# A change to a kernel

A Trainium2 kernel in raw Bass. Each change is traced through the code before it is run; then its result is given, and at the end why.

## The inputs

From the reference program:

~~~python
kernel_name = 'mk_seq_preln_d1_jaxref_r8_ea6a46'
_drawn_inputs = setup_inputs
def setup_inputs(seed: int=0):
    np.random.seed(seed)
    _w = jnp.asarray
    def _L0_attn_setup():
        import jax, jax.numpy as jnp
        import numpy as np
        NQ, NKV, HD, SW = (32, 8, 64, 64)
        QM = NQ // NKV
        def _rope_tables(L):
            inv_freq = (1.0 / 1024.0) ** jnp.linspace(0.0, 1.0, HD // 4)
            inv_freq = jnp.concatenate([inv_freq, jnp.zeros(HD // 4)])
            theta = jnp.arange(L, dtype=jnp.float32)[:, None] * inv_freq[None, :]
            return (jnp.cos(theta), jnp.sin(theta))
        def _apply_rope(x, cos, sin):
            x1, x2 = jnp.split(x, 2, axis=-1)
            return jnp.concatenate([x1 * cos + x2 * sin, -x1 * sin + x2 * cos], axis=-1)
        key = jax.random.key(seed)
        k1, k2, k3 = jax.random.split(key, 3)
        B, L, D = (1, 256, 256)
        x = jax.random.normal(k1, (B, L, D), jnp.float32)
        W_qkv = jax.random.normal(k2, (D, (NQ + 2 * NKV) * HD), jnp.float32) * 0.02
        W_out = jax.random.normal(k3, (NQ * HD, D), jnp.float32) * 0.02
        s = jnp.zeros((1, NKV, QM), jnp.float32)
        return {'x': x, 'W_qkv': W_qkv, 'W_out': W_out, 's': s}
    _L0_attn_in = _L0_attn_setup()
    def _L0_ffn_setup():
        import math
        import jax, jax.numpy as jnp
        import numpy as np
        NUM_EXPERTS = 8
        TOP_K = 2
        CAP_FACTOR = 1.25
        D_MODEL = 256
        D_HIDDEN = 1024
        B, S = (4, 256)
        key = jax.random.key(seed)
        ks = jax.random.split(key, 6)
        x = jax.random.normal(ks[0], (B, S, D_MODEL), dtype=jnp.float32)
        gating_w = jax.random.normal(ks[1], (D_MODEL, NUM_EXPERTS), dtype=jnp.float32) * (1.0 / math.sqrt(D_MODEL))
        w1 = jax.random.normal(ks[2], (NUM_EXPERTS, D_MODEL, D_HIDDEN), dtype=jnp.float32) * (1.0 / math.sqrt(D_MODEL))
        b1 = jnp.zeros((NUM_EXPERTS, D_HIDDEN), dtype=jnp.float32)
        w2 = jax.random.normal(ks[3], (NUM_EXPERTS, D_HIDDEN, D_MODEL), dtype=jnp.float32) * (1.0 / math.sqrt(D_HIDDEN))
        b2 = jnp.zeros((NUM_EXPERTS, D_MODEL), dtype=jnp.float32)
        return {'x': x, 'gating_w': gating_w, 'w1': w1, 'b1': b1, 'w2': w2, 'b2': b2}
    _L0_ffn_in = _L0_ffn_setup()
    _d = {'L0_attn_x': _L0_attn_in['x'], 'L0_attn_W_qkv': _L0_attn_in['W_qkv'], 'L0_attn_W_out': _L0_attn_in['W_out'], 'L0_attn_s': _L0_attn_in['s'], 'L0_ffn_gating_w': _L0_ffn_in['gating_w'], 'L0_ffn_w1': _L0_ffn_in['w1'], 'L0_ffn_b1': _L0_ffn_in['b1'], 'L0_ffn_w2': _L0_ffn_in['w2'], 'L0_ffn_b2': _L0_ffn_in['b2']}
    _x0 = _d['L0_attn_x']
    _d['L0_attn_x'] = jax.random.normal(jax.random.fold_in(jax.random.key(seed), 1), (4, 512, 256), dtype=_x0.dtype)
    del _x0
    return _d
def setup_inputs(seed=0):
    import zlib
    import numpy as np
    out = dict(_drawn_inputs(seed))
    spreads = {'L0_attn_s': (0.0, 0.1), 'L0_ffn_b1': (0.0, 0.1), 'L0_ffn_b2': (0.0, 0.1)}
    factors = {}
    for name, (base, spread) in spreads.items():
        noise = np.random.default_rng([zlib.crc32(name.encode()), seed]).standard_normal(out[name].shape)
        drawn = base * np.exp(spread * noise) if base else spread * noise
        out[name] = jnp.asarray(drawn.astype(out[name].dtype))
    for name, factor in factors.items():
        out[name] = (out[name] * factor).astype(out[name].dtype)
    return out
~~~

## The kernel

This version passes the check below. Parts that the changes do not touch are left out, as marked.

~~~python
from contextlib import ExitStack
import concourse.bass as bass
from concourse import mybir
from concourse.alu_op_type import AluOpType as ALU
F32 = mybir.dt.float32
F32R = mybir.dt.float32r
U32 = mybir.dt.uint32
ACT = mybir.ActivationFunctionType
AX = mybir.AxisListType.X
P = 128
B, L, D = 4, 512, 256
T = B * L
TILES = T // P
TPB = L // P
KC = D // P
NKV, QM, HD = 8, 4, 64
NQ = NKV * QM
GROUPS = B * NKV
BAND = 64
GW = QM * HD + 2 * HD
RH = HD // 4
PAIRS = QM // 2
UNITS = QM * TPB
E, HID, CAP, TOPK = 8, 1024, 640, 2
HC = HID // P
SLOTT = CAP // P
HALF = CAP // 2
EPS = 1e-5
SCALE = HD ** -0.5
MASKED = -3.0e38
NOWHERE = 1.0e6
ROW = D + 1 + E
RING = 6
BLK = 32
QUADS = P // BLK
BLOCKS = L // BLK
KV, Q01, Q23 = 0, 1, 2
CHUNKS = 3
def moe_layer(nc, x, w_qkv, w_out, sink, gate_w, w1, b1, w2, b2, rope, out):
    ctx = ExitStack()
    with ctx:
        slot_rows = nc.dram_tensor("slot_rows", (E * CAP, ROW), F32, kind="Internal").ap()
        v_rows = nc.dram_tensor("v_rows", (P, TPB * HD), F32, kind="Internal").ap()
        recip_rows = nc.dram_tensor("recip_rows", (P, BLK), F32, kind="Internal").ap()
        def sem(name):
            return ctx.enter_context(nc.semaphore(name))
        def sb(name, shape, dt=F32, c=ctx):
            return c.enter_context(nc.sbuf_tensor(name, shape, dt))
        banks = [ctx.enter_context(nc.psum_tensor(f"bank{i}", [P, 512], F32)) for i in range(8)]
        FFN2 = banks[3:8]
        PV, SCORE, PROJ = banks[0:4], banks[4:7], banks[7]
        SCORE_OF = [(1, 2), (0, 1), (2, 0), (1, 2), (0, 1), (2, 0), (1, 2), (1, 0)]
        LN_TILES = TILES - TPB
        x_sb = sb("x_sb", [P, TILES, D])
        identity = sb("identity", [P, P])
        stats = sb("stats", [P, LN_TILES, 6])
        mean_var = sb("mean_var", [P, LN_TILES, 2])
        var_eps = sb("var_eps", [P, LN_TILES])
        std = sb("std", [P, LN_TILES])
        rstd0 = sb("rstd0", [P, LN_TILES])
# ... lines 61 to 66 left out
        x2T = sb("x2T", [P, TPB * KC, P])
# ... lines 68 to 90 left out
        s_const = sem("s_const")
        s_x_in = [None] + [sem(f"s_x_in{b}") for b in range(1, B)]
        s_w_in = [sem(f"s_w_in{i}") for i in range(2)]
        s_w_hi = sem("s_w_hi")
        s_w_lo = sem("s_w_lo")
        s_v_out = sem("s_v_out")
        s_v_in = [sem(f"s_v_in{i}") for i in range(2)]
        s_recip_out = sem("s_recip_out")
        s_recip_in = sem("s_recip_in")
        s_wo_in = sem("s_wo_in")
        s_sink_in = sem("s_sink_in")
        s_small_in = sem("s_small_in")
        s_gate_in = sem("s_gate_in")
        s_bias_in = sem("s_bias_in")
        s_pool = sem("s_pool")
        s_pool2 = sem("s_pool2")
        s_ln = sem("s_ln")
        s_sink = sem("s_sink")
        s_denom = sem("s_denom")
        s_place = sem("s_place")
        s_route = sem("s_route")
        s_top = sem("s_top")
        s_var = sem("s_var")
        s_std = sem("s_std")
        s_log = sem("s_log")
        s_norm = sem("s_norm")
        s_norm_turned = sem("s_norm_turned")
        s_xT_hi = sem("s_xT_hi")
        s_xT_lo = sem("s_xT_lo")
        s_late = sem("s_late")
        s_turn = sem("s_turn")
# ... lines 122 to 147 left out
        s_zero_rows = sem("s_zero_rows")
# ... lines 149 to 198 left out
        wo_sb = sb("wo_sb", [P, NKV * 2, D], c=actx)
        xcur = [sb(f"xcur{i}", [P, 2, KC, L], F32R, c=actx) for i in range(2)]
        MASK_W = 2 * L - P
# ... lines 202 to 217 left out
        sink_exp = sb("sink_exp", [P, UNITS], c=actx)
# ... lines 219 to 223 left out
        ones, before = recip_wide[:, 0, 0:P], heads_sb[:, 0, 0:P]
# ... lines 225 to 245 left out
        AHEAD = {
# ... lines 247 to 249 left out
        def start_ahead(eng, name):
            for s in AHEAD[name]:
                eng.sem_inc(s, 1)
        def later(n):
            return not isinstance(n, int) or n > 0
        x_rows = x.rearrange("b (t p) d -> p (b t) d", p=P)
        out_rows = out.rearrange("b (t p) d -> p (b t) d", p=P)
        out_tokens = out.rearrange("b l d -> (b l) d")
        PROJ_PAIR_AT = {-16: 0, -14: 1}
        PROJ_AT = {-6: Q23}
        CHUNK_OUT_AT = {-14: (KV, Q01), -5: (Q23,)}
        TURN_V_AT, V_NEXT_AT = -8, -7
        ROT_AT = {1: Q23, -12: KV, -11: Q01}
        SPLIT_AT = -10
        PV_AT, at = {}, 0
        for n, blocks in [(20, 5), (22, 5), (24, 6)]:
            PV_AT[n] = range(at, at + blocks)
            at += blocks
        SINK_AT, DENOM_AT, RECIP_AT = 15, 16, 17
        HEADS_AT = 25
        Y_AT = {28: 0, 30: 1}
        Y_FIRST_OUT_AT, Y_OUT_AT, RESIDUAL_AT = 30, 31, 34
        ODD_ORDER = (1, 0)
        LAST_RESIDUAL_AT = {29: 0, 31: 1}
        def head_tile(n):
            return 2 * (n // 8) + n % 2, n // 2 % TPB
# ... lines 276 to 287 left out
                    if 0 <= done < B - 1:
                        route((g % NKV) * UNITS + n, done, False)
                    ahead(g * UNITS + n)
            for r in range(ROUTE_STEPS):
                route(r, B - 1, True)
        STATS_AT = {16 + 5: 1, 16 + 6: 3, 16 + 7: 0, 16 + 8: 2}
        VAR_AT, STD_AT, RSTD_AT = 16 + 10, 16 + 11, 16 + 12
        TURN_X_AT = 34
        X2T_AT = {35: (0, 1)}
        NORM2_AT = {37: 0, 38: 1, 40: 2, 42: 3}
        IDS_AT = 41
        LOGITS_AT, CENTRE_AT = 50, 51
        TOP_AT, SHIFT_AT, INDEX_AT, ONEHOT_AT, CHOSEN_AT = 52, 53, 53, 54, 55
        GATE_EXP_AT, GATE_SUM_AT, GATES_AT, TOP_SUM_AT, WEIGHTS_AT = 56, 57, 58, 59, 60
        COUNT_AT = 66
        PLACE_AT, PICK_AT, SLOT_AT, INDICES_AT = 67, 68, 69, 70
        SCATTER_AT = {75: 0, 76: 1, 78: 2, 91: 3, 92: 4, 94: 5, 107: 6, 108: 7}
        ROUTE_STEPS = 112
        def mean_part_of(eng):
            return eng.tensor_tensor(mean_part[:, :, :], mean_var[:, 0:TPB, 0].unsqueeze(2).broadcast_to([P, TPB, E]),
                                     gate_cols[:, :].unsqueeze(1).broadcast_to([P, TPB, E]), ALU.mult)
        def scale_logits(eng):
            return eng.tensor_tensor(logits[:, :, :], logits[:, :, :],
                                     rstd[:, 0:TPB].unsqueeze(2).broadcast_to([P, TPB, E]), ALU.mult)
        def shift_logits(eng):
            return eng.tensor_tensor(gates[:, :, :], logits[:, :, :],
                                     top_val[:, :, 0].unsqueeze(2).broadcast_to([P, TPB, E]), ALU.subtract)
        def mark_chosen(eng):
            return eng.tensor_tensor(chosen[:, :, :], onehot[:, :, 0, :],
                                     onehot[:, :, 1, :], ALU.add)
        def scale_gates(eng):
            return eng.tensor_tensor(gates[:, :, :], gates[:, :, :],
                                     gate_sum[:, :].unsqueeze(2).broadcast_to([P, TPB, E]), ALU.mult)
        def gates_of_chosen(eng):
            return eng.tensor_tensor(top_gates[:, :, :], gates[:, :, :], chosen[:, :, :].bitcast(F32), ALU.mult)
        def weights_of(eng):
            return eng.tensor_tensor(xn2[:, :, D + 1:ROW], gates[:, :, :],
                                     top_sum[:, :].unsqueeze(2).broadcast_to([P, TPB, E]), ALU.mult)
        def pick(eng):
            return eng.tensor_tensor(picked[:, :, :, :], onehot[:, :, :, :],
                                     prefix[:, :, :].unsqueeze(2).broadcast_to([P, TPB, TOPK, E]), ALU.mult)
        LATE_STATS_AT = {(b - 1) * UNITS + 3 + 2 * t: (b - 1) * TPB + t for b in range(1, B) for t in range(TPB)}
        LATE_VAR_AT, LATE_STD_AT, LATE_RSTD_AT = 2 * UNITS + 10, 2 * UNITS + 10, 2 * UNITS + 11
        LATE_PERIODS = [3, 4, 5, 6, 7, 8, 12, 13, 15, 16, 20, 21]
        LATE_NORM_AT = {p * UNITS + 2: i for i, p in enumerate(LATE_PERIODS)}
        LATE_TURN_AT = {p * UNITS + 4: i for i, p in enumerate(LATE_PERIODS)}
        LATE_HI_AT = {p * UNITS + 6: i for i, p in enumerate(LATE_PERIODS)}
        LATE_LO_AT = {p * UNITS + 7: i for i, p in enumerate(LATE_PERIODS)}
        def xT_part(n, part):
            b, t = divmod(n, TPB)
            return xcur[b % 2][:, part, :, t * P:(t + 1) * P]
        NORM_BANKS = banks[0:4]
        def norm_bank(n):
            return NORM_BANKS[n] if n < TPB else PROJ
        def chunk_bank(c):
            return PV[3] if c == KV else PROJ
        def turned_bank(half, last):
            return PV[2 + half] if last else PV[1 + half]
        def count_bank(last):
            return PV[3] if last else PV[1]
        def chunk_cols(c):
            return slice(QM * HD, GW) if c == KV else slice((c - Q01) * P, (c - Q01) * P + P)
        block = ctx.enter_context(nc.Block())
        @block.sync
        def _(sp):
            for t in range(TPB):
                sp.dma_start(x_sb[:, t, :], x_rows[:, t, :]).then_inc(s_tile_in[t], 16)
            QW, KW = NQ * HD, NKV * HD
            w_rows = w_qkv.rearrange("(c p) n -> p c n", p=P)
            def load_w(g, j):
                if later(g - 1):
                    sp.wait_ge(s_w_lo, g - 1)
                k = g % NKV
                sp.dma_start(w_raw[j][:, :, 0:QM * HD],
                             w_rows[:, :, bass.ds(k * (QM * HD), QM * HD)]).then_inc(s_w_in[j], 16)
                sp.dma_start(w_raw[j][:, :, QM * HD:QM * HD + HD],
                             w_rows[:, :, bass.ds(k * HD + QW, HD)]).then_inc(s_w_in[j], 16)
                sp.dma_start(w_raw[j][:, :, QM * HD + HD:GW],
                             w_rows[:, :, bass.ds(k * HD + (QW + KW), HD)]).then_inc(s_w_in[j], 16)
            def swap_halves(g, c):
                q = g * CHUNKS + c
                sp.wait_ge(s_chunk_out, q + 1)
                for base in (0,) if c == KV else (0, HD):
                    for to, of in ((0, HD // 2), (HD // 2, 0)):
                        sp.dma_start(swap_sb[c][base + to:base + to + RH, :],
                                     chunk_sb[c][base + of:base + of + RH, :]).then_inc(s_swapped[c], 16)
            def k_twice(g, j):
                sp.wait_ge(s_rot, g * CHUNKS + 1)
                sp.dma_start(qk_st[j][HD:P, PAIRS, :], qk_st[j][0:HD, PAIRS, :]).then_inc(s_k_twice, 16)
            def v_out(g):
                sp.wait_ge(s_v_next, g + 1)
                if g > 0:
                    sp.wait_ge(s_v_in[(g - 1) % 2], ((g - 1) // 2 + 1) * (16 * QUADS))
                sp.dma_start(v_rows, v_next[:, :, :].rearrange("p t d -> p (t d)")).then_inc(s_v_out, 16)
            def v_in(g, j):
                sp.wait_ge(s_v_out, g * 16 + 16)
                if later(g - 1):
                    sp.wait_ge(s_pv, g - 1 + 1)
                for a in range(QUADS):
                    sp.dma_start(v_quads[j][a * BLK:(a + 1) * BLK, :, :],
                                 v_rows.rearrange("(c j) n -> j c n", j=BLK)).then_inc(s_v_in[j], 16)
            def load_x(b):
                sp.dma_start(x_sb[:, b * TPB:(b + 1) * TPB, :],
                             x_rows[:, b * TPB:(b + 1) * TPB, :]).then_inc(s_x_in[b], 16)
            def load_wo(k):
                for p in range(PAIRS):
                    sp.dma_start(wo_sb[p * HD:(p + 1) * HD, 2 * k:2 * k + 2, :],
                                 w_out.rearrange("(k m d) n -> d k m n", m=QM, d=HD)[:, k, 2 * p:2 * p + 2, :]
                                 ).then_inc(s_wo_in, 16)
            def recip_out(g):
                sp.wait_ge(s_recip, g + 1)
                if g > 0:
                    sp.wait_ge(s_recip_in, g * 32)
                sp.dma_start(recip_rows, recip_t[:, :]).then_inc(s_recip_out, 16)
            def recip_spread(g):
                sp.wait_ge(s_recip_out, g * 16 + 16)
                if later(2 * g):
                    sp.wait_ge(s_heads, 2 * g + 1)
                for p in range(PAIRS):
                    sp.dma_start(recip_wide[p * HD:(p + 1) * HD, :, :].rearrange("p a (c i) -> p a c i", i=BLK),
                                 recip_rows.rearrange("(x a c) i -> x a c i", x=1, a=QUADS)[:, :, p * 8:p * 8 + 8, :]
                                 .broadcast_to([HD, QUADS, 8, BLK])).then_inc(s_recip_in, 16)
            load_w(0, 0)
            sp.dma_start(rope_sb[:, :, :], rope).then_inc(s_small_in, 16)
            sp.dma_start(sink_all[:, :], sink.rearrange("a k m -> a (k m)").partition_broadcast(P)
                         .rearrange("p a n -> p (a n)")).then_inc(s_sink_in, 16)
            sp.dma_start(gate_sb[:, :, :], gate_w.rearrange("(c p) e -> p c e", p=P)).then_inc(s_gate_in, 16)
            load_w(1, 1)
            v_out(0)
            v_in(0, 0)
            swap_halves(0, Q23)
            load_x(1)
            load_w(2, 0)
            def zero_rows(e):
                sp.dma_start(slot_rows[e * CAP:(e + 1) * CAP, :].rearrange("(p j) d -> p j d", p=P),
                             x2T[:, 0:KC + 1, :].rearrange("p c d -> p (c d)")[:, 0:ROW].unsqueeze(1)
                             .broadcast_to([P, CAP // P, ROW])).then_inc(s_zero_rows, 16)
            def out_init(b):
                sp.wait_ge(s_residual, (b + 1) * 2 * NKV)
                sp.dma_start(out_rows[:, b * TPB:(b + 1) * TPB, :],
                             x_sb[:, b * TPB:(b + 1) * TPB, :]).then_inc(s_out_init, 16)
            for g in range(GROUPS - 1):
                if g > 0:
# ... lines 431 to 434 left out
                k_twice(g + 1, (g + 1) % 2)
                if g + 3 < GROUPS:
                    load_w(g + 3, (g + 3) % 2)
                v_out(g + 1)
                v_in(g + 1, (g + 1) % 2)
                swap_halves(g + 1, Q23)
                if g < NKV:
                    load_wo(g)
                if g + 2 < B:
                    load_x(g + 2)
                if g < E:
                    zero_rows(g)
                if g % NKV == 1 and g > NKV:
                    out_init(g // NKV - 1)
            sp.wait_ge(s_proj, GROUPS * CHUNKS)
            sp.dma_start(w1_raw[:, :, :], w1[0].rearrange("(c p) n -> p c n", p=P)).then_inc(s_w1_in, 16)
            sp.dma_start(w2_raw[:, :, :], w2[0].rearrange("(c p) n -> p c n", p=P)).then_inc(s_w2_in, 16)
            recip_out(GROUPS - 2)
# ... lines 453 to 461 left out
            def slots_in(e):
                if e > 1:
                    sp.wait_ge(s_added, (e - 1) * SLOTT * 16)
                sp.dma_start(slots[e % 2][:, :, :], slot_rows[e * CAP:(e + 1) * CAP, :]
                             .rearrange("(p j) d -> p j d", j=SLOTT)).then_inc(s_slots_in[e % 2], 16)
# ... lines 467 to 477 left out
        def _(pool):
            steps = [0]
            def own(ins):
                steps[0] += 1
                ins.then_inc(s_pool, 1)
                pool.wait_ge(s_pool, steps[0])
            own(nc.gpsimd.memset(identity[:, :], 0.0))
            nc.gpsimd.affine_select(out=identity[:, :], in_=identity[:, :], compare_op=ALU.not_equal, fill=1.0,
                                    base=0, pattern=[[-1, P]], channel_multiplier=1).then_inc(s_const, 1)
            for buf in swap_sb:
                nc.gpsimd.memset(buf[:, :], 0.0)
            own(nc.gpsimd.memset(x2T[:, 0:KC + 1, :], 0.0))
            nc.gpsimd.memset(x2T[:, KC, 0:1].bitcast(U32), int(NOWHERE)).then_inc(s_const, 1)
            def split(g, j, half):
                pool.wait_ge(s_w_in[j], half * 48 + 48)
                if later(g - 1):
                    pool.wait_ge(s_proj, (g - 1) * CHUNKS)
                nc.gpsimd.tensor_copy(w_hi[j][:, :, :], w_raw[j][:, :, :]).then_inc(s_w_hi, 1)
                pool.wait_ge(s_w_hi, g + 1)
                if g == 0:
                    pool.wait_ge(s_norm, TPB)
                nc.gpsimd.tensor_tensor(w_lo[j][:, :, :], w_raw[j][:, :, :], w_hi[j][:, :, :].bitcast(F32),
                                        ALU.subtract).then_inc(s_w_lo, 1)
            pool.wait_ge(s_const, 2)
            for a in range(QUADS):
                own(nc.gpsimd.iota(mask[a * BLK:(a + 1) * BLK, :].rearrange("p (t c j) -> p t c j", c=QUADS, j=BLK),
# ... lines 504 to 515 left out
            pool.wait_ge(s_pool2, 3)
            nc.gpsimd.tensor_copy(before_r[:, :], before[:, :]).then_inc(s_const, 1)
            split(0, 0, 0)
            before_group = steps[0]
            ROT_STEPS = 2
            def rotate(g, j, c):
                q = g * CHUNKS + c
                rows = slice(0, HD) if c == KV else slice(0, P)
                pool.wait_ge(s_chunk_out, q + 1)
                pool.wait_ge(s_swapped[c], g * 32 if c == KV else g * 64 if c == Q01 else (g + 1) * 64)
                if c == KV and g > 1:
                    pool.wait_ge(s_scores, (g - 1) * UNITS)
# ... lines 528 to 532 left out
                if q == Q23:
                    pool.wait_ge(s_rot, Q23)
                nc.gpsimd.tensor_tensor(qk_st[j][rows, PAIRS if c == KV else c - Q01, :], straight, swapped,
                                        ALU.add).then_inc(s_rot, 1)
            pool.wait_ge(s_small_in, 16)
            def pool_step(n, g, j):
# ... lines 539 to 543 left out
                if n == SINK_AT:
                    pool.wait_ge(s_neg_max, g * UNITS + UNITS)
                    nc.gpsimd.tensor_tensor(
                        sink_arg[:, :].rearrange("p (c t h) -> p c t h", c=PAIRS, h=2),
                        neg_max[j][:, :].rearrange("p (c t h) -> p c t h", c=PAIRS, h=2),
                        sink_all[:, (g % NKV) * QM:(g % NKV + 1) * QM].rearrange("p (c h) -> p c h", h=2).unsqueeze(2)
                        .broadcast_to([P, PAIRS, TPB, 2]), ALU.add).then_inc(s_sink_arg, 1)
                if n == DENOM_AT:
                    pool.wait_ge(s_probs, g * UNITS + UNITS)
                    pool.wait_ge(s_sink_exp, g + 1)
                    if later(g):
                        pool.wait_ge(s_recip, g)
                    nc.gpsimd.tensor_tensor(denom[:, :], sums[j][:, :], sink_exp[:, :], ALU.add).then_inc(s_denom, 1)
                if n == RESIDUAL_AT and g < GROUPS - 1:
                    for i, odd in enumerate(ODD_ORDER):
# ... lines 559 to 564 left out
            def pool_route(r, b, last):
# ... lines 566 to 570 left out
                if r in SCATTER_AT:
                    c = SCATTER_AT[r]
                    if c == 0:
                        pool.wait_ge(s_routed, b + 1)
                        pool.wait_ge(s_zero_rows, 16 * E)
                        pool.wait_ge(s_ids, b + 1)
                        pool.wait_ge(s_weights, b + 1)
                    if c % TOPK == 0:
                        pool.wait_ge(s_norm2, b * TPB + c // TOPK + 1)
                    nc.gpsimd.indirect_dma_start(
                        slot_rows, bass.IndirectOffsetOnAxis(ap=scatter_idx[:, c:c + 1], axis=0),
                        xn2[:, c // TOPK, :], None, bounds_check=E * CAP - 1, oob_is_err=False).then_inc(s_scattered, 16)
            split(1, 1, 0)
            all_periods(pool, pool_step, pool_route, lambda m: None)
            def add_rows(e):
                pool.wait_ge(s_out_init, 16 * B)
                if e > 0:
                    pool.wait_ge(s_added, e * SLOTT * 16)
                for s in range(SLOTT):
                    pool.wait_ge(s_weighted, e * SLOTT + s + 1)
                    nc.gpsimd.indirect_dma_start(
                        out_tokens, bass.IndirectOffsetOnAxis(ap=slots[e % 2][:, s, D:D + 1].bitcast(U32), axis=0),
                        expert_sb[:, s, :], None, bounds_check=T - 1, oob_is_err=False,
                        compute_op=ALU.add).then_inc(s_added, 16)
# ... lines 595 to 603 left out
                if e > 0:
                    add_rows(e - 1)
            add_rows(E - 1)
            pool.wait_ge(s_added, E * SLOTT * 16)
        @block.scalar
        def _(act):
            def inverse_root(n, tiles):
                nc.scalar.activation(std[:, 0:tiles], var_eps[:, 0:tiles], ACT.Ln).then_inc(s_log, 1)
                act.wait_ge(s_log, n + 1)
                nc.scalar.activation(rstd0[:, 0:tiles], std[:, 0:tiles], ACT.Exp, scale=-0.5).then_inc(s_std, 1)
            def root(n):
                act.wait_ge(s_var, n + 1)
                inverse_root(n, (TPB, LN_TILES)[n])
            def norm_hi(n):
                act.wait_ge(s_norm_turned, n + 1)
                if n // TPB > 1:
                    act.wait_ge(s_proj, (n // TPB - 1) * NKV * CHUNKS)
                nc.scalar.activation(xT_part(n, 0), norm_bank(n)[:, 0:D].rearrange("p (c q) -> p c q", c=KC),
                                     ACT.Copy).then_inc(s_xT_hi, 1)
            def chunk_out(g, c):
                q = g * CHUNKS + c
                act.wait_ge(s_proj, q + 1 if g == 0 or c == Q23 else g * CHUNKS + 2)
                if g > 0:
                    act.wait_ge(s_rot, q - CHUNKS + 1)
                if c == Q23:
                    act.wait_ge(s_v_turned, g + 1)
                nc.scalar.activation(chunk_sb[c][:, :].rearrange("p (c a i) -> p a c i", a=QUADS, i=BLK),
                                     chunk_bank(c)[:, :].rearrange("p (a c i) -> p a c i", a=QUADS, i=BLK),
                                     ACT.Copy).then_inc(s_chunk_out, 1)
            def v_copy(g):
                act.wait_ge(s_v_turned, g + 1)
                if g > 0:
                    act.wait_ge(s_v_out, g * 16)
                nc.scalar.activation(v_next[:, :, :], PROJ[:, 0:TPB * HD].rearrange("p (c d) -> p c d", d=HD),
                                     ACT.Copy).then_inc(s_v_next, 1)
            def act_step(n, g, j):
                if n in CHUNK_OUT_AT:
                    for c in CHUNK_OUT_AT[n]:
                        chunk_out(g, c)
                if n == V_NEXT_AT:
                    v_copy(g)
                if 0 <= n < UNITS:
                    act.wait_ge(s_neg_max, g * UNITS + n + 1)
                    nc.scalar.activation(probs[(g * UNITS + n) % RING][:, :], probs[(g * UNITS + n) % RING][:, :], ACT.Exp,
                                         bias=neg_max[j][:, n:n + 1], scale=-1.0,
                                         accum_out=sums[j][:, n:n + 1]).then_inc(s_probs, 1)
                if n == Y_FIRST_OUT_AT and g < GROUPS - 1:
                    act.wait_ge(s_y_high, 2 * g + 2)
                    if later(g):
                        act.wait_ge(s_residual, 2 * g - 1)
                    nc.scalar.activation(y_sb[1][:, 1, :], PV[3][:, 0:D], ACT.Copy).then_inc(s_y_first_out, 1)
                if n == Y_OUT_AT and g < GROUPS - 1:
                    act.wait_ge(s_y, 2 * g + 2 + 1)
                    nc.scalar.activation(y_sb[1][:, 0, :], PV[1][:, 0:D], ACT.Copy).then_inc(s_y_out, 1)
                    if later(g):
                        act.wait_ge(s_residual, 2 * g)
                    for second in range(2):
                        ins = nc.scalar.activation(y_sb[0][:, second, :], PV[2 * second][:, 0:D], ACT.Copy)
                    ins.then_inc(s_y_out, 1)
                if n == SINK_AT:
                    act.wait_ge(s_sink_arg, g + 1)
                    if later(g):
                        act.wait_ge(s_denom, g)
                    nc.scalar.activation(sink_exp[:, :], sink_arg[:, :], ACT.Exp).then_inc(s_sink_exp, 1)
            root(0)
            for n in range(TPB):
                norm_hi(n)
            chunk_out(0, KV)
            chunk_out(0, Q01)
            v_copy(0)
            chunk_out(0, Q23)
            def act_ahead(m):
                if m == LATE_STD_AT:
                    root(1)
                if m in LATE_NORM_AT:
                    i = LATE_NORM_AT[m]
                    act.wait_ge(s_late, 1)
                    act.wait_ge(s_v_out, (LATE_PERIODS[i] + 1) * 16)
                    nc.scalar.activation(xn1, x_sb[:, TPB + i, :], ACT.Identity,
                                         bias=bias_late[:, i:i + 1], scale=rstd_late[:, i:i + 1]).then_inc(s_norm, 1)
                if m in LATE_HI_AT:
                    norm_hi(TPB + LATE_HI_AT[m])
            X2T_LAST = max(X2T_AT)
            def norm2(b, t):
                if t == 0:
                    act.wait_ge(s_rstd, b + 1)
                    if later(b):
                        act.wait_ge(s_scattered, b * (16 * TPB * TOPK))
                nc.scalar.activation(xn2[:, t, 0:D], x_sb[:, b * TPB + t, :], ACT.Identity,
                                     bias=norm_bias[:, t:t + 1], scale=rstd[:, t:t + 1]).then_inc(s_norm2, 1)
            def act_route(r, b, last):
                if r == (X2T_LAST + 1 if last else STD_AT):
                    act.wait_ge(s_var, b + 3)
                    inverse_root(b + 2, TPB)
                if r in X2T_AT:
                    act.wait_ge(s_zero_rows, 16 * E)
                    for half in X2T_AT[r]:
                        act.wait_ge(s_x_turned, b * 2 + half + 1)
                        nc.scalar.activation(x2T[:, half * 4:half * 4 + 4, :],
                                             turned_bank(half, last)[:, :].rearrange("p (c q) -> p c q", c=4),
                                             ACT.Copy).then_inc(s_x2T, 1)
                if r in NORM2_AT and not last:
                    norm2(b, NORM2_AT[r])
                if r == GATE_EXP_AT:
                    act.wait_ge(s_shifted, b + 1)
                    nc.scalar.activation(gates[:, :, :], gates[:, :, :], ACT.Exp).then_inc(s_gate_exp, 1)
                    if last:
                        for t in range(TPB):
                            norm2(b, t)
# ... lines 713 to 718 left out
            def w1_split(e):
                act.wait_ge(s_w1_in, e * 16 + 16)
                if later(e):
                    act.wait_ge(s_hidden, e * HC)
                nc.scalar.activation(w1_hi[:, :, :], w1_raw[:, :, :], ACT.Copy).then_inc(s_w1_hi, 1)
            def w2_split(e):
                act.wait_ge(s_w2_in, e * 16 + 16)
                if e > 1:
                    act.wait_ge(s_expert, (e - 1) * SLOTT)
                nc.scalar.activation(w2_hi[e % 2][:, :, :], w2_raw[:, :, :], ACT.Copy).then_inc(s_w2_hi, 1)
            def slots_split(e):
                for c in range(3):
                    act.wait_ge(s_slots_turned, e * 3 + (c + 1))
                    n0, n1 = c * 512, min(KC * CAP, c * 512 + 512)
                    nc.scalar.activation(slots_hi[:, n0:n1], banks[c][:, 0:n1 - n0],
                                         ACT.Copy).then_inc(s_slots_hi, 1)
            def relus(e):
                for c in range(HC):
                    n = e * HC + c
                    act.wait_ge(s_hidden, n + 1)
                    if later(n - 1):
                        act.wait_ge(s_hidden_lo, n - 1)
                    for half in range(2):
                        ins = nc.scalar.activation(hidden[c % 2][:, half * HALF:(half + 1) * HALF],
                                                   banks[4 + 2 * (c % 2) + half][:, 0:HALF], ACT.Relu,
                                                   bias=b1_sb[:, e, c:c + 1])
                    ins.then_inc(s_relu, 1)
            def weigh(e):
                for s in range(SLOTT):
                    act.wait_ge(s_expert_sb, e * SLOTT + s + 1)
                    nc.scalar.activation(expert_sb[:, s, :], expert_sb[:, s, :], ACT.Copy,
                                         scale=slots[e % 2][:, s, D + 1 + e:D + 2 + e]).then_inc(s_weighted, 1)
            w1_split(0)
            w2_split(0)
# ... lines 753 to 761 left out
        def _(dve):
            start_ahead(dve, "dve")
            ln_steps, route_steps = [0], [0]
            def ln(ins):
                ln_steps[0] += 1
                ins.then_inc(s_ln, 1)
                dve.wait_ge(s_ln, ln_steps[0])
            def var_of(tiles):
                nc.vector.tensor_scalar(var_eps[:, 0:tiles], mean_var[:, 0:tiles, 1], EPS, None, ALU.add).then_inc(s_var, 1)
            def rstd_of(n, tiles):
                dve.wait_ge(s_std, n + 1)
                ln(nc.vector.tensor_tensor(newton[:, 0:tiles], rstd0[:, 0:tiles], rstd0[:, 0:tiles], ALU.mult))
                ln(nc.vector.tensor_tensor(newton[:, 0:tiles], newton[:, 0:tiles], var_eps[:, 0:tiles], ALU.mult))
                ln(nc.vector.tensor_scalar(newton[:, 0:tiles], newton[:, 0:tiles], -0.5, 1.5, ALU.mult, ALU.add))
                ln(nc.vector.tensor_tensor(rstd[:, 0:tiles], rstd0[:, 0:tiles], newton[:, 0:tiles], ALU.mult))
            def layernorm(n, first, tiles):
                for t in range(tiles):
                    dve.wait_ge(s_tile_in[t], 16)
                    ln(nc.vector.bn_stats(stats[:, t, :], x_sb[:, first + t, :]))
                    ln(nc.vector.bn_aggr(mean_var[:, t, :], stats[:, t, :]))
                var_of(tiles)
                rstd_of(n, tiles)
            def normalise(n, t):
                nc.vector.tensor_scalar(xn2[:, n % TPB, 0:D], x_sb[:, n, :], mean_var[:, t, 0:1],
                                        rstd[:, t:t + 1], ALU.subtract, ALU.mult).then_inc(s_norm, 1)
            def norm_lo(n):
                dve.wait_ge(s_xT_hi, n + 1)
                nc.vector.tensor_tensor(xT_part(n, 1), norm_bank(n)[:, 0:D].rearrange("p (c q) -> p c q", c=KC),
                                        xT_part(n, 0).bitcast(F32), ALU.subtract).then_inc(s_xT_lo, 1)
            def dve_step(n, g, j):
                if 0 <= n < UNITS:
                    U = g * UNITS + n
                    h, t = head_tile(n)
                    dve.wait_ge(s_scores, U + 1)
                    nc.vector.tensor_tensor_reduce(
                        probs[(g * UNITS + n) % RING][:, :], SCORE[SCORE_OF[n // 2][n % 2]][:, :], mask[:, L - P - t * P:2 * L - P - t * P], -SCALE,
                        sink_neg[:, (g % NKV) * QM + h:(g % NKV) * QM + h + 1], ALU.add, ALU.min, neg_max[j][:, n:n + 1]).then_inc(s_neg_max, 1)
                u = n - 3
                if 0 <= u < UNITS and u % 2 == 0:
# ... lines 801 to 871 left out
                def step(ins):
                    route_steps[0] += 1
                    ins.then_inc(s_route, 1)
                    dve.wait_ge(s_route, route_steps[0])
# ... lines 876 to 977 left out
            def dve_ahead(m):
                if m in LATE_STATS_AT:
                    i = LATE_STATS_AT[m]
                    dve.wait_ge(s_x_in[1 + i // TPB], 16)
                    ln(nc.vector.bn_stats(stats[:, i, :], x_sb[:, TPB + i, :]))
                    ln(nc.vector.bn_aggr(mean_var[:, i, :], stats[:, i, :]))
# ... lines 984 to 993 left out
            def slots_split(e):
                for c in range(3):
                    n0, n1 = c * 512, min(KC * CAP, c * 512 + 512)
                    dve.wait_ge(s_slots_hi, e * 3 + (c + 1))
                    nc.vector.tensor_tensor(slots_lo[:, n0:n1], banks[c][:, 0:n1 - n0],
                                            slots_hi[:, n0:n1].bitcast(F32), ALU.subtract).then_inc(s_slots_lo, 1)
            def hidden_split(e):
                if later(e):
                    dve.wait_ge(s_expert, e * SLOTT)
                for c in range(HC):
                    n = e * HC + c
                    dve.wait_ge(s_relu, n + 1)
                    nc.vector.tensor_copy(hidden_hi[:, c, :], hidden[c % 2][:, :]).then_inc(s_hidden_hi, 1)
                    dve.wait_ge(s_hidden_hi, n + 1)
                    nc.vector.tensor_tensor(hidden_lo[:, c, :], hidden[c % 2][:, :],
                                            hidden_hi[:, c, :].bitcast(F32), ALU.subtract).then_inc(s_hidden_lo, 1)
            def rows_out(e):
                if later(e):
                    dve.wait_ge(s_added, e * SLOTT * 16)
                for s in range(SLOTT):
                    dve.wait_ge(s_expert, e * SLOTT + (s + 1))
                    nc.vector.tensor_tensor(expert_sb[:, s, :], FFN2[s][:, 0:D],
                                            b2_sb[:, e, :], ALU.add).then_inc(s_expert_sb, 1)
# ... lines 1017 to 1024 left out
        def _(pe):
            start_ahead(pe, "pe")
            pe.wait_ge(s_const, 2)
            def turn_norm(n):
                pe.wait_ge(s_norm, n + 1)
                for kc in range(KC):
                    ins = nc.tensor.transpose(norm_bank(n)[:, kc * P:(kc + 1) * P],
                                              xn2[:, n, kc * P:(kc + 1) * P] if n < TPB else xn1[:, kc * P:(kc + 1) * P],
                                              identity[:, :])
                ins.then_inc(s_norm_turned, 1)
            def pe_ahead(m):
                if m in LATE_TURN_AT:
                    pe.wait_ge(s_chunk_out, (m // UNITS + 1) * CHUNKS + Q01 + 1)
                    turn_norm(TPB + LATE_TURN_AT[m])
            def project(g, j, c):
                q = g * CHUNKS + c
                if c == KV:
                    pe.wait_ge(s_w_lo, g + 1)
                    pe.wait_ge(s_xT_lo, (g // NKV + 1) * TPB)
                if c == Q23:
                    pe.wait_ge(s_v_next, g + 1)
                for kc in range(KC):
                    for m, (part, w) in enumerate([(0, w_hi[j]), (1, w_hi[j]), (0, w_lo[j])]):
                        ins = nc.tensor.matmul(chunk_bank(c)[:, :], w[:, kc, chunk_cols(c)], xcur[g // NKV % 2][:, part, kc, :],
                                               start=(kc == 0 and m == 0), stop=(kc == KC - 1 and m == 2))
                ins.then_inc(s_proj, 1)
# ... lines 1051 to 1069 left out
            def turn_v(g):
                pe.wait_ge(s_chunk_out, g * CHUNKS + Q01 + 1)
                if g - 1 in LATE_PERIODS:
                    pe.wait_ge(s_xT_lo, TPB + LATE_PERIODS.index(g - 1) + 1)
                for c in range(TPB):
                    ins = nc.tensor.transpose(PROJ[:, c * HD:(c + 1) * HD],
                                              chunk_sb[KV][HD:P, c * P:(c + 1) * P],
                                              identity[HD:P, HD:P])
                ins.then_inc(s_v_turned, 1)
            def pe_step(n, g, j):
                if 0 <= n < UNITS and n % 2 == 0:
                    h, t = head_tile(n)
                    U = g * UNITS + n
                    if n == 0:
                        pe.wait_ge(s_rot, g * CHUNKS + Q01 + 1)
                        pe.wait_ge(s_k_twice, g * 16 + 16)
                    if n == UNITS // 2:
                        pe.wait_ge(s_rot, g * CHUNKS + Q23 + 1)
                    if later(U - 1):
                        pe.wait_ge(s_neg_max, U - 1)
                    for hh in range(2):
                        half = slice(hh * HD, (hh + 1) * HD)
                        nc.tensor.matmul(SCORE[SCORE_OF[n // 2][hh]][:, :], qk_st[j][half, h // 2, t * P:(t + 1) * P],
                                         qk_st[j][half, PAIRS, :], start=True, stop=True).then_inc(s_scores, 1)
                if n in PV_AT:
                    if PV_AT[n][0] == 0:
# ... lines 1096 to 1099 left out
                        if g + 2 < GROUPS:
                            pe.wait_ge(s_chunk_out, (g + 2) * CHUNKS + KV + 1)
                        if g % NKV == 1 and g > NKV:
                            pe.wait_ge(s_x2T, 2 * (g // NKV))
# ... lines 1104 to 1120 left out
                if n in PROJ_AT:
                    project(g, j, PROJ_AT[n])
                if n in Y_AT:
                    half = Y_AT[n]
                    pe.wait_ge(s_heads, 2 * g + (half if g == GROUPS - 1 else 1) + 1 + 1)
                    if g < NKV and half == 0:
                        pe.wait_ge(s_wo_in, (g + 1) * (16 * PAIRS))
                    if g == GROUPS - 1:
                        for a in (2 * half, 2 * half + 1):
                            for h in range(2):
                                ins = nc.tensor.matmul(
                                    PV[half][:, (a % 2) * D:(a % 2 + 1) * D], heads_sb[:, a, h * P:(h + 1) * P],
                                    wo_sb[:, (g % NKV) * 2 + h, :], start=(h == 0), stop=(h == 1))
# ... lines 1134 to 1157 left out
            pe.wait_ge(s_gate_in, 16)
            pe.wait_ge(s_const, 3)
            pe.wait_ge(s_xT_lo, TPB)
            for kc in range(KC):
# ... lines 1162 to 1208 left out
            pe.wait_ge(s_place, B)
            nc.tensor.transpose(PV[3][:, 0:E * HC], b1_rows[:, :], identity[0:E * HC, 0:E * HC]).then_inc(s_b1_turned, 1)
            def turn_slots(e):
                pe.wait_ge(s_slots_in[e % 2], (e // 2) * 16 + 16)
                if later(e):
                    pe.wait_ge(s_slots_lo, e * 3)
                    pe.wait_ge(s_hidden, e * HC)
                for m in range(KC * SLOTT):
                    kc, s = divmod(m, SLOTT)
                    ins = nc.tensor.transpose(banks[m // 4][:, (m % 4) * P:(m % 4 + 1) * P],
                                              slots[e % 2][:, s, kc * P:(kc + 1) * P], identity[:, :])
                    if m % 4 == 3 or m == KC * SLOTT - 1:
                        ins.then_inc(s_slots_turned, 1)
# ... lines 1222 to 1239 left out
            def to_rows(e):
                pe.wait_ge(s_w2_lo, e + 1)
                W2X = [(hidden_hi, w2_hi[e % 2]), (hidden_hi, w2_lo[e % 2]), (hidden_lo, w2_hi[e % 2])]
                for s in range(SLOTT):
                    for c in range(HC):
                        if s == 0:
                            pe.wait_ge(s_hidden_lo, e * HC + (c + 1))
                        for m, (a, w) in enumerate(W2X):
                            ins = nc.tensor.matmul(FFN2[s][:, 0:D], a[:, c, s * P:(s + 1) * P], w[:, c, :],
                                                   start=(c == 0 and m == 0), stop=(c == HC - 1 and m == 2))
                    ins.then_inc(s_expert, 1)
# ... lines 1251 to 1270 left out
_INS = ["L0_attn_x", "L0_attn_W_qkv", "L0_attn_W_out", "L0_attn_s", "L0_ffn_gating_w",
        "L0_ffn_w1", "L0_ffn_b1", "L0_ffn_w2", "L0_ffn_b2"]
def kernel(**inputs):
# ... lines 1274 to 1278 left out
    for name in _INS:
        a = np.ascontiguousarray(inputs[name])
        arrays[f"in_{name}"] = a
        args.append(nc.dram_tensor(f"in_{name}", a.shape, F32, kind="ExternalInput").ap())
    arrays["rope"] = rope_tables()
    args.append(nc.dram_tensor("rope", arrays["rope"].shape, F32, kind="ExternalInput").ap())
    args.append(nc.dram_tensor("out", (B, L, D), F32, kind="ExternalOutput").ap())
# ... lines 1286 to 1289 left out
~~~

## The check

Each version is built for the chip and then run in the instruction-level simulator with its race detector on. The run must end, and the outputs must be finite and agree with the reference within bounds. A version can fail by a data race, a semaphore race, a deadlock, NaN or inf, wrong values, a read of memory that it has not written, or a refusal by the build. The simulator fills memory that was never written with NaN and refuses most reads of bytes that still belong to an earlier tile.

## Change 1, to the kernel above

~~~diff
--- before.py
+++ after.py
@@ -112,7 +112,6 @@
         s_top = sem("s_top")
         s_var = sem("s_var")
         s_std = sem("s_std")
-        s_log = sem("s_log")
         s_norm = sem("s_norm")
         s_norm_turned = sem("s_norm_turned")
         s_xT_hi = sem("s_xT_hi")
@@ -257,7 +256,7 @@
         out_tokens = out.rearrange("b l d -> (b l) d")
         PROJ_PAIR_AT = {-16: 0, -14: 1}
         PROJ_AT = {-6: Q23}
-        CHUNK_OUT_AT = {-14: (KV, Q01), -5: (Q23,)}
+        CHUNK_OUT_AT = {-15: KV, -14: Q01, -5: Q23}
         TURN_V_AT, V_NEXT_AT = -8, -7
         ROT_AT = {1: Q23, -12: KV, -11: Q01}
         SPLIT_AT = -10
@@ -291,10 +290,10 @@
             for r in range(ROUTE_STEPS):
                 route(r, B - 1, True)
         STATS_AT = {16 + 5: 1, 16 + 6: 3, 16 + 7: 0, 16 + 8: 2}
-        VAR_AT, STD_AT, RSTD_AT = 16 + 10, 16 + 11, 16 + 12
+        VAR_AT, STD_AT, RSTD_AT = 16 + 10, 32 + 7, 32 + 11
         TURN_X_AT = 34
         X2T_AT = {35: (0, 1)}
-        NORM2_AT = {37: 0, 38: 1, 40: 2, 42: 3}
+        NORM2_AT = {44: 0, 45: 1, 46: 2, 47: 3}
         IDS_AT = 41
         LOGITS_AT, CENTRE_AT = 50, 51
         TOP_AT, SHIFT_AT, INDEX_AT, ONEHOT_AT, CHOSEN_AT = 52, 53, 53, 54, 55
@@ -327,7 +326,7 @@
             return eng.tensor_tensor(picked[:, :, :, :], onehot[:, :, :, :],
                                      prefix[:, :, :].unsqueeze(2).broadcast_to([P, TPB, TOPK, E]), ALU.mult)
         LATE_STATS_AT = {(b - 1) * UNITS + 3 + 2 * t: (b - 1) * TPB + t for b in range(1, B) for t in range(TPB)}
-        LATE_VAR_AT, LATE_STD_AT, LATE_RSTD_AT = 2 * UNITS + 10, 2 * UNITS + 10, 2 * UNITS + 11
+        LATE_VAR_AT, LATE_STD_AT, LATE_RSTD_AT = 2 * UNITS + 10, 2 * UNITS + 12, 2 * UNITS + 15
         LATE_PERIODS = [3, 4, 5, 6, 7, 8, 12, 13, 15, 16, 20, 21]
         LATE_NORM_AT = {p * UNITS + 2: i for i, p in enumerate(LATE_PERIODS)}
         LATE_TURN_AT = {p * UNITS + 4: i for i, p in enumerate(LATE_PERIODS)}
@@ -386,14 +385,6 @@
                 for a in range(QUADS):
                     sp.dma_start(v_quads[j][a * BLK:(a + 1) * BLK, :, :],
                                  v_rows.rearrange("(c j) n -> j c n", j=BLK)).then_inc(s_v_in[j], 16)
-            def load_x(b):
-                sp.dma_start(x_sb[:, b * TPB:(b + 1) * TPB, :],
-                             x_rows[:, b * TPB:(b + 1) * TPB, :]).then_inc(s_x_in[b], 16)
-            def load_wo(k):
-                for p in range(PAIRS):
-                    sp.dma_start(wo_sb[p * HD:(p + 1) * HD, 2 * k:2 * k + 2, :],
-                                 w_out.rearrange("(k m d) n -> d k m n", m=QM, d=HD)[:, k, 2 * p:2 * p + 2, :]
-                                 ).then_inc(s_wo_in, 16)
             def recip_out(g):
                 sp.wait_ge(s_recip, g + 1)
                 if g > 0:
@@ -416,12 +407,7 @@
             v_out(0)
             v_in(0, 0)
             swap_halves(0, Q23)
-            load_x(1)
             load_w(2, 0)
-            def zero_rows(e):
-                sp.dma_start(slot_rows[e * CAP:(e + 1) * CAP, :].rearrange("(p j) d -> p j d", p=P),
-                             x2T[:, 0:KC + 1, :].rearrange("p c d -> p (c d)")[:, 0:ROW].unsqueeze(1)
-                             .broadcast_to([P, CAP // P, ROW])).then_inc(s_zero_rows, 16)
             def out_init(b):
                 sp.wait_ge(s_residual, (b + 1) * 2 * NKV)
                 sp.dma_start(out_rows[:, b * TPB:(b + 1) * TPB, :],
@@ -438,12 +424,6 @@
                 v_out(g + 1)
                 v_in(g + 1, (g + 1) % 2)
                 swap_halves(g + 1, Q23)
-                if g < NKV:
-                    load_wo(g)
-                if g + 2 < B:
-                    load_x(g + 2)
-                if g < E:
-                    zero_rows(g)
                 if g % NKV == 1 and g > NKV:
                     out_init(g // NKV - 1)
             sp.wait_ge(s_proj, GROUPS * CHUNKS)
@@ -607,13 +587,11 @@
             pool.wait_ge(s_added, E * SLOTT * 16)
         @block.scalar
         def _(act):
-            def inverse_root(n, tiles):
-                nc.scalar.activation(std[:, 0:tiles], var_eps[:, 0:tiles], ACT.Ln).then_inc(s_log, 1)
-                act.wait_ge(s_log, n + 1)
-                nc.scalar.activation(rstd0[:, 0:tiles], std[:, 0:tiles], ACT.Exp, scale=-0.5).then_inc(s_std, 1)
+            def square_root(tiles):
+                nc.scalar.activation(std[:, 0:tiles], var_eps[:, 0:tiles], ACT.Sqrt).then_inc(s_std, 1)
             def root(n):
                 act.wait_ge(s_var, n + 1)
-                inverse_root(n, (TPB, LN_TILES)[n])
+                square_root((TPB, LN_TILES)[n])
             def norm_hi(n):
                 act.wait_ge(s_norm_turned, n + 1)
                 if n // TPB > 1:
@@ -638,8 +616,7 @@
                                      ACT.Copy).then_inc(s_v_next, 1)
             def act_step(n, g, j):
                 if n in CHUNK_OUT_AT:
-                    for c in CHUNK_OUT_AT[n]:
-                        chunk_out(g, c)
+                    chunk_out(g, CHUNK_OUT_AT[n])
                 if n == V_NEXT_AT:
                     v_copy(g)
                 if 0 <= n < UNITS:
@@ -668,11 +645,33 @@
             root(0)
             for n in range(TPB):
                 norm_hi(n)
+            act.wait_ge(s_const, 1)
+            nc.scalar.activation(sink_exp[:, 0:1], identity[:, 0:1], ACT.Exp)
             chunk_out(0, KV)
             chunk_out(0, Q01)
             v_copy(0)
             chunk_out(0, Q23)
+            def load_x(b):
+                act.dma_start(x_sb[:, b * TPB:(b + 1) * TPB, :],
+                             x_rows[:, b * TPB:(b + 1) * TPB, :]).then_inc(s_x_in[b], 16)
+            def load_wo(k):
+                for p in range(PAIRS):
+                    act.dma_start(wo_sb[p * HD:(p + 1) * HD, 2 * k:2 * k + 2, :],
+                                 w_out.rearrange("(k m d) n -> d k m n", m=QM, d=HD)[:, k, 2 * p:2 * p + 2, :]
+                                 ).then_inc(s_wo_in, 16)
+            def zero_rows(e):
+                act.dma_start(slot_rows[e * CAP:(e + 1) * CAP, :].rearrange("(p j) d -> p j d", p=P),
+                             x2T[:, 0:KC + 1, :].rearrange("p c d -> p (c d)")[:, 0:ROW].unsqueeze(1)
+                             .broadcast_to([P, CAP // P, ROW])).then_inc(s_zero_rows, 16)
+            X_LOAD_AT = {1: 1, UNITS + 3: 2, 2 * UNITS + 3: 3}
             def act_ahead(m):
+                if m in X_LOAD_AT:
+                    load_x(X_LOAD_AT[m])
+                if m < NKV * UNITS and m % UNITS == 8:
+                    load_wo(m // UNITS)
+                if m < E * UNITS and m % UNITS == 13:
+                    act.wait_ge(s_const, 2)
+                    zero_rows(m // UNITS)
                 if m == LATE_STD_AT:
                     root(1)
                 if m in LATE_NORM_AT:
@@ -694,7 +693,7 @@
             def act_route(r, b, last):
                 if r == (X2T_LAST + 1 if last else STD_AT):
                     act.wait_ge(s_var, b + 3)
-                    inverse_root(b + 2, TPB)
+                    square_root(TPB)
                 if r in X2T_AT:
                     act.wait_ge(s_zero_rows, 16 * E)
                     for half in X2T_AT[r]:
@@ -770,6 +769,7 @@
                 nc.vector.tensor_scalar(var_eps[:, 0:tiles], mean_var[:, 0:tiles, 1], EPS, None, ALU.add).then_inc(s_var, 1)
             def rstd_of(n, tiles):
                 dve.wait_ge(s_std, n + 1)
+                ln(nc.vector.reciprocal(rstd0[:, 0:tiles], std[:, 0:tiles]))
                 ln(nc.vector.tensor_tensor(newton[:, 0:tiles], rstd0[:, 0:tiles], rstd0[:, 0:tiles], ALU.mult))
                 ln(nc.vector.tensor_tensor(newton[:, 0:tiles], newton[:, 0:tiles], var_eps[:, 0:tiles], ALU.mult))
                 ln(nc.vector.tensor_scalar(newton[:, 0:tiles], newton[:, 0:tiles], -0.5, 1.5, ALU.mult, ALU.add))
~~~

### Trace

1. The hunks, in order.
 - `s_log` is deleted.
 - `CHUNK_OUT_AT` becomes one chunk per step: KV at -15, Q01 at -14, Q23 at -5.
 - Route steps: STD 27 to 39, RSTD 28 to 43, norm2 to 44..47.
 - Late steps: STD 42 to 44, RSTD 43 to 47.
 - `load_x`, `load_wo` and `zero_rows` leave the sync queue (`s_x_in`, `s_wo_in`, `s_zero_rows`).
 - Ln followed by Exp becomes one `ACT.Sqrt` into `std`, incrementing `s_std`.
 - `act_step` calls `chunk_out` once per key.
 - ScalarE gains `wait_ge(s_const, 1)` and an Exp of `identity[:, 0:1]` into `sink_exp[:, 0:1]`.
 - The three loaders reappear as `act.dma_start`, issued from `act_ahead`.
 - `act_route` calls `square_root(TPB)`.
 - `rstd_of` gains `reciprocal(rstd0, std)`.

2. `s_log`: its printed uses were the increment and wait in `inverse_root`. Both are gone, and both callers now call `square_root`, so no printed name dangles.

3. Does `chunk_out(g, KV)` at step -15 wait for work behind it? For g > 0 it waits `s_proj >= g*3 + 2`. `PROJ_PAIR_AT` has entries at -16 and -14; `project_pair` is left out, so the second increment is taken at the worst place, -14. ScalarE at step 1 of period G then waits for TensorE's step 2 on group G+1. At step 2 TensorE issues the scores of units 2 and 3 under `s_neg_max >= U - 1`. With U = 16G+2 that is 16G+1 results, so unit 16G, which VectorE makes at step 0. That needs step 0's scores, not ScalarE's step 1.

4. Among the other users of that window are the previous group's n = 16, 17 and 18. TensorE has no `PV_AT` entry there (20, 22, 24). VectorE's u = n-3 work at n = 17 concerns units 14 and 15, whose Exps ScalarE issued in the previous period. The old PV[3] and PROJ contents leave at steps 30 and 31, which are steps 14 and 15 of the earlier period. The `s_rot >= q - 2` wait here refers to the previous group's KV rotation, at -12, earlier than this step. No printed wait closes a cycle.

5. Does `s_chunk_out` keep its order? It counts KV, Q01, Q23 for each group, at -15, -14, -5. The wait `(g+2)*CHUNKS + KV + 1` at n = 20 falls on step 4 of the next period, after step 1, where that KV copy now sits. The numbering is intact.

6. Inverse root: who writes `rstd0` before it is read? `reciprocal(rstd0[:, 0:tiles], std[:, 0:tiles])` follows `dve.wait_ge(s_std, n + 1)`, which the Sqrt increments. `ln(...)` increments `s_ln` and waits on it, so the next multiply sees the reciprocal. The operands are F32 SBUF tiles; the Trainium skill's ScalarE page advises VectorE's reciprocal beside a Sqrt.

7. Can the next Sqrt overwrite `std` under the reciprocal? It first waits `s_var`. VectorE issues that increment in a later `var_of`, after `rstd_of` has waited for its own reciprocal. `var_eps` is likewise rewritten only after the Newton steps that read it have been waited for. The count is root(0) at 1, root(1) at 2, and batch b at `s_var >= b + 3`, unchanged. Numerically, r0 = 1/std, then r0*(1.5 - 0.5*r0*r0*v), is the right Newton step for v^-0.5. That page's sqrt caution is a loose error budget, measured at most 58 ULP on [1,2), and the correction squares such an error away.

8. Late schedule: the last late stats are for b = 3, t = 3, at 32+3+6 = 41; variance 42, Sqrt 44, finish 47, first late normalisation 3*16+2 = 50. `dve_ahead` is partly left out, but `act.wait_ge(s_late, 1)` guards the consumer.

9. Route schedule: variance 26, Sqrt 39, RSTD 43, norm2 44 to 47. Act's x2T copy at 35 now precedes Sqrt; its `s_x_turned` wait needs TensorE's turn at 34. norm2 waits `s_rstd >= b + 1`. Scaling of the logits follows LOGITS at 50, and the first scatter at 75 waits `s_norm2`. For `last`, ScalarE runs Sqrt at 36 as before. `dve_route` is partly left out; no printed user of the new `rstd` comes between 28 and 43.

10. Exp warm-up: is `identity` written? `affine_select` makes the first `s_const` increment. The second is a later Pool memset, issued after a wait on `s_pool`, so the two increments do not compete out of program order on that FIFO queue. Exp of 0 or 1 is finite.

11. Does the unsemaphored write to `sink_exp[:, 0:1]` race? Pool reads `sink_exp` only after `s_sink_exp`, incremented by the full-width Exp at SINK_AT, which replaces column 0. That Exp waits `s_sink_arg`, reached through scores, rotations and `s_chunk_out`. The last is incremented by `chunk_out(0, KV)`, queued behind the warm-up. The skill's PSUM page calls ScalarE strict FIFO, so the warm-up precedes the rewrite.

12. `load_x` on ScalarE: b = 1 at m = 1, b = 2 at 19, b = 3 at 35; VectorE first needs them at 3, 19 and 35. Does m = 19 lock? ScalarE's step 19 needs `s_neg_max >= 20`, made in VectorE's step 19. `all_periods` is partly left out, but its printed end runs `ahead(g * UNITS + n)` after the steps, so that reduction is queued before VectorE's wait on `s_x_in[2]`. ScalarE can then issue the load. m = 35 repeats this. Each batch has its own semaphore and its own columns of `x_sb`, previously unwritten.

13. `zero_rows`: m = 13, 29, ..., 125, eight calls, 128 increments. Source rows span x2T[0:3], 384 columns, of which ROW = 265 are used; `wait_ge(s_const, 2)` covers the zero memset and the NOWHERE write. Scatter and the x2T overwrite both wait `16 * E` = 128, the whole total, so mixed completions cannot mislead them. All eight issues precede route 0 in ScalarE's order.

14. `load_wo(k)`: m = 16k+8, two DMAs of 16. TensorE waits `(g+1)*32` at n = 28, m = 16g+28. For g = 0 the wait is at 28, while `load_wo(1)` is issued at 24. Could k = 1's partial increments meet the wait for k = 0? The DMA page warns that in-flight DMAs sharing a semaphore may do so, and no wait on `s_wo_in` separates the two issues.

15. How new is that exposure? Formerly `load_wo(1)` came after `v_in(2)`, also on one issuing queue and one semaphore, with no printed wait for `load_wo(0)`. Now k = 0 is issued at m = 8 and k = 1 sixteen steps later, behind sixteen Exp waits on score work, so its normal completion is far ahead. The formal hazard is not closed, but the move neither adds a second queue nor changes the counts. It remains the residual risk. The last, k = 7, is issued at 120 and waited for at 140.

16. ScalarE DMAs are HWDGE; with sync that makes two HWDGE issuers, the number the skill allows. No transpose or cast is involved.

17. Weighing: the schedule moves, the inverse root and the warm-up all close. The riskiest access is TensorE's read of `wo_sb` behind the cumulative `s_wo_in` count; `pe.wait_ge(s_wo_in, (g + 1) * (16 * PAIRS))` holds it with the same increments from one queue, though strict hardware order is not proved. The forecast is a pass, with a semaphore race as the main alternative.

Verdict before the run: it passes the check (chance of passing: 82 in 100).

### Result

The version failed with a semaphore race.

~~~text
SemaphoreRace: PE (I-8762) waits for semaphore $113 s_wo_in >= 96, which can be met by Activation (I-2904) (incremented it to 80), Activation (I-2905) (incremented it to 96) and also by Activation (I-2971) (incremented it to 112), Activation (I-2972) (incremented it to 128): on hardware the wait may pass after either.
~~~

## Trying a fix

Step 14 found this fault, and step 15 set it aside. In the message, 80 and 96 belong to `load_wo(2)`; 112 and 128 belong to `load_wo(3)`, issued at m = 56 before the wait for 96 at m = 60. Each load must follow its predecessor's completion.

~~~diff
--- before.py
+++ after.py
@@ -656,4 +656,6 @@
                              x_rows[:, b * TPB:(b + 1) * TPB, :]).then_inc(s_x_in[b], 16)
             def load_wo(k):
+                if k > 0:
+                    act.wait_ge(s_wo_in, k * (16 * PAIRS))
                 for p in range(PAIRS):
                     act.dma_start(wo_sb[p * HD:(p + 1) * HD, 2 * k:2 * k + 2, :],
~~~

Before `load_wo(k)` exactly k * 32 increments have been issued, so the new wait has one way to pass, and every later increment follows all those that TensorE's wait counts. This covers every k. The earlier loads wait on nothing behind ScalarE, so no cycle appears; counts and space are unchanged. The remaining risk is a second fault, such as the `s_const` wait of the warm-up, that this report hid. Chance of passing: 88 in 100.

The patched version passed the check.

The pass confirms that ordering each load behind the previous load's increments removes the race; the patched version was not run on a chip. The patch cures the fault and gives up any overlap of successive weight loads. "Each load must follow its predecessor's completion" is too strong: following TensorE's wait also serves. Calling `load_wo` at step 15, behind ScalarE's `s_y` wait, would likely do that; the `s_y` increment is left out.

## Why change 1 failed

Between DMAs that share a semaphore, an uncounted increment is safe only if ordered after the wait or after the increments counted. The Trainium skill's DMA page gives the reason: a DMA's engines finish independently, so a later DMA can fill an earlier one's count. A chip could read `wo_sb` before it lands. Formerly, `v_in(g + 1, ...)` before `load_wo(g)` waited on `s_v_out`, raised by a DMA issued after `load_wo(g - 1)` on the same queue, which likely showed that load landed.

The trace in hindsight. Step 14 asked the right question, of loads 0 and 1. Step 15 then dismissed it, saying of the sixteen Exp waits, "so its normal completion is far ahead". Usual timing was taken for order. The Exps by themselves show that TensorE reached the scores of step 24, four steps short of its wait.

The message names a later pair. Loads 0 and 1 were likely kept apart by `load_x(2)`, issued between them on the same queue, whose completion VectorE awaits before the scores that ScalarE needs at step 24; that serves because an engine's increment lands only after its earlier writes, and both loads likely run on all 16 engines. `load_x(3)` likely does the same for loads 1 and 2; no x load follows.

Step 15 also said the old `load_wo(1)` came "with no printed wait for `load_wo(0)`". No wait there names `s_wo_in`, but the load followed `v_in(2)`, whose own wait on a later DMA of that queue is printed: `sp.wait_ge(s_v_out, g * 16 + 16)`, here 48. Comparing that DMA completion with the Exp waits would likely have shown the protection lost. Step 17 repeated the error in calling the count held.

Step 4 is wrong on a detail: the copies at 30 and 31 read PV[3], PV[1], PV[0] and PV[2], not `PROJ`, which `chunk_out` and `v_copy` empty.

To carry over. When a wait counts only some of the DMAs that share one semaphore, check that the increments of each later DMA are ordered after that wait, or after all the increments that it counts, and check again when the DMAs move to another queue. A gap in steps gives that order only if some wait in front of the later DMA depends on one of the two.
